# A change to a kernel

A Trainium2 kernel in raw Bass. Each change is traced through the code before it is run; then its result is given, and at the end why.

## The inputs

From the reference program:

~~~python
kernel_name = 'mk_conv_preact_d2_conv_nhwc64_r2_83c83b'
~~~

The reference program's inputs, by name, type and shape:

~~~text
x: float32 [32, 64, 32, 32]
L0_conv_qkv_w: float32 [64, 192]
L0_conv_qkv_b: float32 [192]
L0_conv_proj_w: float32 [64, 64]
L0_conv_proj_b: float32 [64]
L0_conv_meta_w1: float32 [2, 128]
L0_conv_meta_b1: float32 [128]
L0_conv_meta_w2: float32 [128, 4]
L0_conv_meta_b2: float32 [4]
L0_conv_tau: float32 [4]
L0_conv_ln1_g: float32 [64]
L0_conv_ln1_b: float32 [64]
L0_conv_ln2_g: float32 [64]
L0_conv_ln2_b: float32 [64]
L0_conv_ffn_w1: float32 [64, 256]
L0_conv_ffn_b1: float32 [256]
L0_conv_ffn_w2: float32 [256, 64]
L0_conv_ffn_b2: float32 [64]
L1_conv_conv_w: float32 [16, 64]
L1_conv_W1: float32 [448, 448]
L1_conv_b1: float32 [448]
L1_conv_W2: float32 [448, 448]
L1_conv_b2: float32 [448]
L1_conv_out_w: float32 [64, 7]
~~~

## The kernel

This version passes the check below. Parts that the changes do not touch are left out, as marked.

~~~python
from contextlib import ExitStack
import numpy as np
import concourse.bass as bass
from concourse import mybir
F32 = mybir.dt.float32
U32 = mybir.dt.uint32
ALU = mybir.AluOpType
ACT = mybir.ActivationFunctionType
X = mybir.AxisListType.X
B, C, H, W = 32, 64, 32, 32
PAIRS = B // 2
PIX = H * W
WS, SHIFT, HEADS = 8, 4, 4
DH = C // HEADS
TOK = WS * WS
UNITS = 2 * PAIRS
COLS = 512
WIN = 8
DUOS = 4 * UNITS
FFN = 4 * C
META = 128
NORM_FLOOR = 1e-18
HALVES = ((0, 64), (64, 128))
ACT_HEADS, POOL_HEADS = range(0, 3), range(3, 4)
EXP_LN = "natural_log_exp_and_others"
BLOCKS = 16
TOP = 6
OC = C // 10 + 1
INDIM = TOP * C + TOK
MT = INDIM // 4
OUTDIM = TOK * OC
def after(eng, sem, count, limit=None):
    if isinstance(count, int):
        if limit is not None:
            count = min(count, limit)
        if count <= 0:
            return
    eng.wait_ge(sem, count)
def there(index, limit):
    return not isinstance(index, int) or 0 <= index < limit
def build(nc, x, qkv_w, proj_w, meta_w1, meta_b1, meta_w2, meta_b2, tau, ffn_w1, ffn_b1, ffn_w2,
          conv_w, mlp_w1, mlp_b1, mlp_w2, mlp_b2, out_w, c_vecs, c_consts, c_rel, c_mask, c_iota,
          rec_dram, bias_dram, out):
    with ExitStack() as whole:
        def sb(stack, name, shape, dt=F32):
            return stack.enter_context(nc.sbuf_tensor(name, shape, dt))
        def ps(stack, name, shape):
            return stack.enter_context(nc.psum_tensor(name, shape, F32))
        def sem(stack, name):
            return stack.enter_context(nc.semaphore(name))
# ... lines 51 to 55 left out
        bq, bk, bv, proj_bias, g1, b1, g2, b2, ffn_bias = (vecs[:, n:n + 1] for n in range(9))
        mean_image = sb(whole, "mean_image_sb", [128, 128])[:, :]
        mean_group = sb(whole, "mean_group", [128, 128])
        def group_norm(stage, tag, src, dst, arrive, copy_out=None):
# ... lines 60 to 68 left out
            def columns(a):
                return a.rearrange("c (h w) -> c w h", w=W)
# ... lines 71 to 88 left out
            def tensor(eng, p, k):
                if there(p + 1, PAIRS):
                    after(eng, n["rowsum"], p + 2)
                    after(eng, n["centred"], p)
                    eng.matmul(mean_ps[1 - k][:, 0:W], mean_group[:, :], rowsum[:, 1 - k], start=True, stop=True)\
                       .then_inc(n["mean"], 1)
                if there(p - 1, PAIRS):
                    after(eng, n["sqsum"], p)
                    after(eng, n["ln"], p - 2)
                    eng.matmul(var_ps[1 - k][:, 0:W], mean_group[:, :], sqsum[:, 1 - k],
                               start=True, stop=True).then_inc(n["var"], 1)
            def scalar(eng, p, k):
                if there(p, PAIRS):
# ... lines 102 to 112 left out
            def pool(eng, p, k):
                if there(p, PAIRS):
                    after(eng, n["rstd"], p + 1)
                    after(eng, n["square"], p + 1)
                    v = dst[:, p].rearrange("c (h w) -> c h w", w=W)
                    eng.tensor_tensor(v, v, rstd[:, k].unsqueeze(1).broadcast_to([128, H, W]),
                                      ALU.mult).then_inc(n["normed"], 1)
            def run(eng, step, beside=lambda eng, i, k: None):
                def two(i):
                    for k in range(2):
                        step(eng, 2 * i + k, k)
                        beside(eng, i, k)
# ... lines 125 to 140 left out
        wq, wk, wv = (wqkv[:, n] for n in range(3))
        wp = sb(attention, "wp", [128, 128])
        bp = sb(attention, "bp", [128, 1])
        head_scale = sb(attention, "head_scale", [128, HEADS])
        bias_tab = sb(attention, "bias_tab", [128, 4, 2, HEADS, TOK])
        with ExitStack() as stage:
# ... lines 147 to 173 left out
            CHUNKS = TOK * TOK // COLS
            assert CHUNKS == PAIRS // 2
            def column(v):
                return v.rearrange("(c a) -> c a", a=1)
# ... lines 178 to 184 left out
            def x_arrives(eng, p, k):
                after(eng, x_in[k], ((p - k) // 2 + 1) * 32)
            n1, gn_run, gn_v, gn_t, gn_a, gn_p, _ = group_norm(stage, "gn1", xs, xs, x_arrives)
            def bias_tensor(pe, i, k):
                if k == 0:
                    after(pe, hid_ready, i)
                    if isinstance(i, int):
                        pe.wait_ge(w_in, 16 * len(loads))
                    pe.matmul(hid_ps[:, :], mw1[:, :], rel[:, i], start=True, stop=True)\
                      .then_inc(hid_ps_ready, 1)
                else:
                    after(pe, hid_ready, i + 1)
                    after(pe, bias_rows_ready, i)
                    pe.matmul(bias_ps[0:HEADS, :], mw2[:, :], hid[:, :], start=True, stop=True)\
                      .then_inc(bias_ps_ready, 1)
            def bias_scalar(act, i, k):
                if k == 0:
                    if isinstance(i, int):
                        act.wait_ge(w_in, 16 * len(loads))
                    after(act, hid_ps_ready, i + 1)
                    after(act, bias_ps_ready, i)
                    act.activation(hid[:, :], hid_ps[:, :], ACT.Relu, bias=mb1[:, 0:1]).then_inc(hid_ready, 1)
                else:
                    after(act, bias_ps_ready, i + 1)
                    act.activation(bias_rows[:, i], bias_ps[0:HEADS, :], ACT.Identity,
                                   bias=mb2[:, 0:1]).then_inc(bias_rows_ready, 1)
            with nc.Block() as block:
                @block.sync
                def _(sp):
                    def load_pair(i, k):
                        after(sp, x_in[k], 32 * i)
                        for a, (lo, hi) in enumerate(HALVES):
                            sp.dma_start(xs[lo:hi, 2 * i + k], x_pairs[a, :, 2 * i + k]).then_inc(x_in[k], 16)
                    sp.dma_start(consts[:, :], c_consts).then_inc(consts_in, 16)
                    load_pair(0, 0)
                    load_pair(0, 1)
                    with sp.Fori(1, PAIRS // 2) as i:
                        load_pair(i, 0)
                        load_pair(i, 1)
                    sp.wait_ge(bias_rows_ready, CHUNKS)
                    sp.dma_start(bias_dram, bias_rows[:, :, :].rearrange("h n m -> h (n m)")).then_inc(bias_out, 16)
                    sp.wait_ge(bias_out, 16)
                    for lo, hi in HALVES:
                        sp.dma_start(bias_q[lo:hi], bias_dram.rearrange("h (q k) -> q h k", k=TOK)).then_inc(bias_in, 16)
                @block.scalar
                def _(act):
                    act.preload_act_table_set(EXP_LN)
                    act.wait_ge(zeroed, 1)
                    for dst, src in loads:
                        act.dma_start(dst, src).then_inc(w_in, 16)
                    act.wait_ge(chain, 4)
                    gn_run(act, gn_a, beside=bias_scalar)
                @block.gpsimd
                def _(pool):
                    pool.memset(wqkv[:, :, :], 0.0)
                    pool.memset(wp[:, :], 0.0).then_inc(zeroed, 1)
                    gn_run(pool, gn_p)
                @block.vector
                def _(dve):
                    links = [0]
                    def link(ins):
                        links[0] += 1
                        ins.then_inc(chain, 1)
                        dve.wait_ge(chain, links[0])
                    link(dve.memset(eps[:, 0:1], 1e-5))
                    link(dve.memset(eps[:, 1:2], NORM_FLOOR))
                    dve.wait_ge(consts_in, 16)
                    link(dve.tensor_scalar(mean_image, sum_image, 1.0 / C, None, ALU.mult))
                    link(dve.tensor_scalar(mean_group[:, :], sum_image, 1.0 / (C * H), None, ALU.mult))
                    gn_run(dve, gn_v)
                    dve.wait_ge(w_in, 16 * len(loads))
                    link(dve.tensor_scalar(tau_sb[:, :], tau_sb[:, :], 0.01, None, ALU.max))
                    link(dve.reciprocal(tau_sb[:, :], tau_sb[:, :]))
                    link(dve.tensor_tensor(head_scale[:, :], tau_sb[:, :], delta, ALU.mult))
                    link(dve.tensor_reduce(small[:, 0:1], pw[:, :], X, ALU.add))
                    link(dve.tensor_scalar(small[:, 1:2], small[:, 0:1], -1.0 / C, None, ALU.mult))
                    for lo, hi in HALVES:
                        link(dve.tensor_scalar(wp[lo:hi, lo:hi], pw[lo:hi, :], small[lo:hi, 1:2], None, ALU.add))
                    dve.wait_ge(bp_mean, 1)
                    link(dve.tensor_tensor(bp[:, :], proj_bias, bp_ps[:, 0:1], ALU.subtract))
                    dve.wait_ge(bias_in, 32)
                    for kind in range(4):
                        for w in range(2):
                            last = dve.tensor_tensor(
                                bias_tab[:, kind, w], bias_q[:, :, :],
                                mask[:, kind, w].unsqueeze(1).broadcast_to([128, HEADS, TOK]), ALU.add)
                    link(last)
                @block.tensor
                def _(pe):
                    pe.wait_ge(chain, 4)
                    gn_run(pe, gn_t, beside=bias_tensor)
                    pe.matmul(bp_ps[:, 0:1], mean_image, proj_bias, start=True, stop=True).then_inc(bp_mean, 1)
        xu = xs[:, :, :].rearrange("c p (j n) -> c (p j) n", j=2)
        def gather_pieces(j):
            for wi in range(2):
                r = 16 * j + WS * wi + SHIFT
                rows = [(r, 0, WS)] if r + WS <= H else [(r, 0, H - r), (0, H - r, WS)]
                for r0, t0, t1 in rows:
                    yield r0, 4, wi, t0, t1, 0, 3, 0, 8
                    yield r0, 28, wi, t0, t1, 3, 4, 0, 4
                    yield r0, 0, wi, t0, t1, 3, 4, 4, 8
        def piece(image, windows, r0, c0, wi, t0, t1, w0, w1, x0, x1):
            img = image.rearrange("c (h w) -> c h w", w=W)[:, r0:r0 + t1 - t0, c0:c0 + (w1 - w0) * (x1 - x0)]
            win = windows.rearrange("c (i j y x) -> c i y j x", i=2, j=4, y=WS)[:, wi, t0:t1, w0:w1, x0:x1]
            return img.rearrange("c h (j x) -> c h j x", x=x1 - x0), win
        forward_loads = [(fw1[lo:hi, a], ffn_w1.rearrange("c (m h) -> c m h", m=2)) for a, (lo, hi) in enumerate(HALVES)]
        forward_loads += [(fw2_in[:, :, :], ffn_w2.rearrange("(m h) c -> h m c", m=2)), (fb1[:, :], ffn_b1)]
        with ExitStack() as stage:
            s = {k: sem(stage, k) for k in (
                "xw_ready", "q_ps_ready", "k_ps_ready", "q_ready", "q_sq_ready", "k_ready", "k_sq_ready",
                "q_norm_ps", "k_norm_ps", "q_ln", "k_ln", "q_rnorm", "k_rnorm", "q_spread", "k_scaled",
                "k_spread", "k_spread_b", "scaled", "xw_saved", "v_ps_ready", "v_spread", "heads_copied", "proj_ps", "centred",
                "var_ps_ready", "var_ln", "rstd_ready", "normed", "skip_ready",
                "scores", "biased", "row_max", "shifted", "exped", "row_sum", "row_recip", "probs",
                "probs_t", "probs_t_copied", "mixed")}
            xw = [sb(stage, f"xw{j}", [128, COLS]) for j in range(2)]
            q_sb, k_sb = ([sb(stage, f"{n}{j}", [128, COLS]) for j in range(2)] for n in ("q_sb", "k_sb"))
            q_sq, k_sq, rq, rk = (sb(stage, n, [128, COLS]) for n in ("q_sq", "k_sq", "rq", "rk"))
            qd = [sb(stage, f"qd{j}", [128, WIN, 2, TOK]) for j in range(2)]
            kx = [sb(stage, f"kx{j}", [128, WIN, HEADS, TOK]) for j in range(2)]
            vd = [sb(stage, f"vd{j}", [128, WIN, 4, 2 * DH]) for j in range(2)]
            sc = sb(stage, "sc", [128, 8, 2, HEADS, TOK])
            pt = [sb(stage, f"pt{k}", [128, 4, 128]) for k in range(2)]
            mx = sb(stage, "mx", [128, 2, 2 * HEADS])
            sm = sb(stage, "sm", [128, 2, 2 * HEADS])
            rs8 = sb(stage, "rs8", [128, 2, 2 * HEADS])
            ob, cc, csq, rs = (sb(stage, n, [128, COLS]) for n in ("ob", "cc", "csq", "rs"))
            s_ps = [ps(stage, f"s_ps{k}", [128, 2, HEADS, TOK]) for k in range(2)]
            t_ps = [ps(stage, f"t_ps{k}", [128, 4, 128]) for k in range(2)]
            o_ps = ps(stage, "o_ps", [128, COLS])
            qn_ps = ps(stage, "qn_ps", [128, COLS])
            kn_ps = ps(stage, "kn_ps", [128, COLS])
            vv_ps = ps(stage, "vv_ps", [128, COLS])
            zero = sem(stage, "zero")
            forward_zero = sem(stage, "forward_zero")
            def units(eng, slot):
                def both(i):
                    for j in range(2):
                        for q in range(4):
                            slot(eng, 2 * i + j, j, q, 8 * i + 4 * j + q)
                for i in (-1, 0, 1):
                    both(i)
                with eng.Fori(2, PAIRS - 1) as i:
                    both(i)
                for i in (PAIRS - 1, PAIRS, PAIRS + 1):
                    both(i)
            def tensor_slot(pe, u, j, q, g):
                n = g - 5
                if there(n, DUOS):
                    m = (q - 1) % 4
                    jn = j if q == 0 else 1 - j
                    after(pe, s["probs_t_copied"], n + 1)
                    if m == 0:
                        after(pe, s["v_spread"], u)
                        after(pe, s["heads_copied"], u - 1)
                    for w in range(2):
                        for a in range(2):
                            for hp in range(2):
                                at = 2 * a + hp
                                win = 2 * m + w
                                last = pe.matmul(
                                    o_ps[32 * at:32 * at + 32, TOK * win:TOK * (win + 1)],
                                    vd[jn][:, win, at], pt[(q + 1) % 2][:, 2 * w + hp, TOK * a:TOK * (a + 1)],
                                    start=True, stop=True)
                    last.then_inc(s["mixed"], 1)
                if q == 0 and there(u, UNITS):
                    after(pe, s["xw_ready"], u + 1)
                    after(pe, s["var_ln"], u - 2, UNITS)
                    for t in range(4):
                        last = pe.matmul(vv_ps[:, 128 * t:128 * (t + 1)], xw[j][:, 128 * t:128 * (t + 1)],
                                         wv, start=True, stop=True)
                    last.then_inc(s["v_ps_ready"], 1)
                if q == 1 and there(u + 2, UNITS):
                    after(pe, s["xw_ready"], u + 3)
                    after(pe, s["q_ln"], u + 2)
                    pe.matmul(qn_ps[:, :], wq, xw[j][:, :], start=True, stop=True).then_inc(s["q_ps_ready"], 1)
                    after(pe, s["k_ln"], u + 2)
                    pe.matmul(kn_ps[:, :], wk, xw[j][:, :], start=True, stop=True).then_inc(s["k_ps_ready"], 1)
                if q == 2 and there(u - 2, UNITS):
                    after(pe, s["q_sq_ready"], u + 3, UNITS)
                    after(pe, s["heads_copied"], u - 1)
                    pe.matmul(qn_ps[:, :], wp[:, :], ob[:, :], start=True, stop=True).then_inc(s["proj_ps"], 1)
                if q == 3 and there(u - 2, UNITS):
                    after(pe, s["v_spread"], u + 1, UNITS)
                    after(pe, s["centred"], u - 1)
                    pe.matmul(vv_ps[:, :], mean_image, csq[:, :], start=True, stop=True)\
                      .then_inc(s["var_ps_ready"], 1)
                if q == 3 and there(u + 2, UNITS):
                    after(pe, s["q_sq_ready"], u + 3)
                    after(pe, s["centred"], u - 1)
                    pe.matmul(qn_ps[:, :], sum_head, q_sq[:, :], start=True, stop=True).then_inc(s["q_norm_ps"], 1)
                n = g - 3
                if there(n, DUOS):
                    after(pe, s["probs"], n + 1)
                    after(pe, s["probs_t_copied"], n - 1)
                    for w in range(2):
                        for hp in range(2):
                            last = pe.transpose(
                                t_ps[(q + 1) % 2][:, 2 * w + hp],
                                sc[:, (4 * j + q - 3) % 8, w, 2 * hp:2 * hp + 2].rearrange("c h k -> c (h k)"),
                                ident)
                    last.then_inc(s["probs_t"], 1)
                n = g + 1
                if there(n, DUOS):
                    m = (q + 1) % 4
                    jn = j if q < 3 else 1 - j
                    after(pe, s["biased"], n - 1)
                    if m == 0:
                        after(pe, s["q_spread"], u + 2)
                        after(pe, s["k_spread"], u + 2)
                        after(pe, s["k_spread_b"], u + 2)
                    for w in range(2):
                        last = pe.matmul(s_ps[(q + 1) % 2][:, w], qd[jn][:, 2 * m + w],
                                         kx[jn][:, 2 * m + w], start=True, stop=True)
                    last.then_inc(s["scores"], 1)
                if q == 2 and there(u + 2, UNITS):
                    after(pe, s["k_sq_ready"], u + 3)
                    pe.matmul(kn_ps[:, :], sum_head, k_sq[:, :], start=True, stop=True).then_inc(s["k_norm_ps"], 1)
            def spread_keys(eng, put, u, j, heads, done):
                after(eng, s["k_scaled"], u + 2)
                after(eng, s["scores"], 4 * u)
                for h in heads:
                    last = put(kx[1 - j][:, :, h], k_sb[1 - j][:, :].rearrange("c (w k) -> c w k", k=TOK), h)
                last.then_inc(s[done], 1)
            def scalar_slot(act, u, j, q, g):
                n = g - 4
                if there(n, DUOS):
                    after(act, s["probs_t"], n + 1)
                    after(act, s["mixed"], n - 1)
                    act.activation(pt[q % 2][:, :, :], t_ps[q % 2][:, :, :], ACT.Copy)\
                       .then_inc(s["probs_t_copied"], 1)
                n = g - 1
                if there(n, DUOS):
                    after(act, s["shifted"], n + 1)
                    t = sc[:, (4 * j + q - 1) % 8]
                    act.activation(t, t, ACT.Exp).then_inc(s["exped"], 1)
                if q == 0 and there(u - 2, UNITS):
                    after(act, s["mixed"], 4 * u - 4)
                    after(act, s["proj_ps"], u - 2)
                    act.activation(ob[:, :], o_ps[:, :], ACT.Identity, bias=bv).then_inc(s["heads_copied"], 1)
                if q == 0 and there(u + 1, UNITS):
                    after(act, s["q_norm_ps"], u + 2)
                    after(act, s["q_spread"], u + 1)
                    act.activation(rq[:, :], qn_ps[:, :], ACT.Ln, bias=eps[:, 1:2]).then_inc(s["q_ln"], 1)
                    after(act, s["k_norm_ps"], u + 2)
                    after(act, s["k_scaled"], u + 1)
                    act.activation(rk[:, :], kn_ps[:, :], ACT.Ln, bias=eps[:, 1:2]).then_inc(s["k_ln"], 1)
                    act.wait_ge(s["q_ln"], u + 2)
                    act.activation(rq[:, :], rq[:, :], ACT.Exp, scale=-0.5).then_inc(s["q_rnorm"], 1)
                    act.wait_ge(s["k_ln"], u + 2)
                    act.activation(rk[:, :], rk[:, :], ACT.Exp, scale=-0.5).then_inc(s["k_rnorm"], 1)
                if q == 1 and there(u + 2, UNITS):
                    after(act, s["q_ps_ready"], u + 3)
                    after(act, s["q_spread"], u + 1)
                    act.activation(q_sb[j][:, :], qn_ps[:, :], ACT.Identity, bias=bq).then_inc(s["q_ready"], 1)
                    after(act, s["k_ps_ready"], u + 3)
                    after(act, s["k_spread"], u + 1)
                    after(act, s["k_spread_b"], u + 1)
                    act.activation(k_sb[j][:, :], kn_ps[:, :], ACT.Identity, bias=bk).then_inc(s["k_ready"], 1)
                    after(act, s["q_norm_ps"], u + 2)
                    act.activation(q_sq[:, :], qn_ps[:, :], ACT.Square, bias=bq).then_inc(s["q_sq_ready"], 1)
                if q == 2 and there(u - 2, UNITS):
                    after(act, s["proj_ps"], u - 1)
                    after(act, s["var_ps_ready"], u - 2)
                    act.activation(csq[:, :], qn_ps[:, :], ACT.Square, bias=bp[:, 0:1])
                    after(act, s["normed"], u - 2)
                    act.activation(cc[:, :], qn_ps[:, :], ACT.Identity, bias=bp[:, 0:1]).then_inc(s["centred"], 1)
                if q == 2 and there(u + 1, UNITS):
                    spread_keys(act, lambda out, keys, h: act.activation(
                        out, keys, ACT.Identity, scale=head_scale[:, h:h + 1]), u, j, ACT_HEADS, "k_spread")
                if q == 3 and there(u + 1, UNITS):
                    after(act, s["xw_ready"], u + 3 if j == 1 else u + 2, UNITS)
                    act.activation(xu[:, u + 1], xw[1 - j][:, :], ACT.Identity, bias=b1).then_inc(s["xw_saved"], 1)
                if q == 3 and there(u - 2, UNITS):
                    after(act, s["var_ps_ready"], u - 1)
                    after(act, s["normed"], u - 2)
                    act.activation(rs[:, :], vv_ps[:, :], ACT.Ln, bias=eps[:, 0:1]).then_inc(s["var_ln"], 1)
                    act.wait_ge(s["var_ln"], u - 1)
                    act.activation(rs[:, :], rs[:, :], ACT.Exp, scale=-0.5).then_inc(s["rstd_ready"], 1)
            def vector_slot(dve, u, j, q, g):
                n = g - 1
                if there(g, DUOS):
                    kind = 2 * (j == 1 and q // 2 == 1) + q % 2
                    after(dve, s["scores"], g + 1)
                    after(dve, s["probs_t"], g - 7)
                    dve.tensor_tensor(sc[:, 4 * j + q], s_ps[q % 2][:, :, :, :], bias_tab[:, kind], ALU.add)\
                       .then_inc(s["biased"], 1)
                if q == 0 and there(u + 2, UNITS):
                    after(dve, s["v_ps_ready"], u + 1)
                    after(dve, s["xw_saved"], u + 1)
                    pair = (u + 2) // 2 if isinstance(u, int) else (u - j) // 2 + 1
                    for pc in gather_pieces(j):
                        img, win = piece(xs[:, pair], xw[j][:, :], *pc)
                        last = dve.tensor_copy(win, img)
                    last.then_inc(s["xw_ready"], 1)
                if there(n, DUOS):
                    after(dve, s["exped"], n + 1)
                    after(dve, s["row_recip"], n - 1)
                    dve.tensor_reduce(sm[:, (q - 1) % 2], sc[:, (4 * j + q - 1) % 8].rearrange("c w h k -> c (w h) k"),
                                      X, ALU.add).then_inc(s["row_sum"], 1)
                if there(g, DUOS):
                    dve.wait_ge(s["biased"], g + 1)
                    after(dve, s["shifted"], g - 1)
                    dve.tensor_reduce(mx[:, q % 2], sc[:, 4 * j + q].rearrange("c w h k -> c (w h) k"), X, ALU.max)\
                       .then_inc(s["row_max"], 1)
                if there(n, DUOS):
                    dve.wait_ge(s["row_sum"], n + 1)
                    after(dve, s["probs"], n - 1)
                    dve.reciprocal(rs8[:, (q - 1) % 2], sm[:, (q - 1) % 2]).then_inc(s["row_recip"], 1)
                if q == 0 and there(u - 3, UNITS):
                    after(dve, s["rstd_ready"], u - 2)
                    dve.tensor_tensor(cc[:, :], cc[:, :], rs[:, :], ALU.mult).then_inc(s["scaled"], 1)
                if q == 0 and there(u - 3, UNITS):
                    after(dve, s["xw_saved"], u - 2)
                    dve.wait_ge(s["scaled"], u - 2)
                    dve.scalar_tensor_tensor(xu[:, u - 3], cc[:, :], g1, xu[:, u - 3], ALU.mult, ALU.add)\
                       .then_inc(s["normed"], 1)
                if q == 1 and there(u, UNITS):
                    after(dve, s["v_ps_ready"], u + 1)
                    after(dve, s["mixed"], 4 * u - 4)
                    vps = vv_ps[:, :].rearrange("c (t a d) -> c t a d", t=4, a=4)
                    for par in range(2):
                        for h2 in range(2):
                            last = dve.tensor_copy(
                                vd[j][64 * h2:64 * h2 + 64, par:WIN:2, :, DH * h2:DH * (h2 + 1)],
                                vps[64 * par:64 * par + 64, :, :, DH * h2:DH * (h2 + 1)])
                    last.then_inc(s["v_spread"], 1)
                if q == 1 and there(u + 1, UNITS):
                    after(dve, s["k_ready"], u + 2)
                    after(dve, s["k_sq_ready"], u + 2)
                    after(dve, s["k_rnorm"], u + 2)
                    dve.tensor_tensor(k_sb[1 - j][:, :], k_sb[1 - j][:, :], rk[:, :], ALU.mult).then_inc(s["k_scaled"], 1)
                    after(dve, s["q_ready"], u + 2)
                    after(dve, s["q_rnorm"], u + 2)
                    after(dve, s["scores"], 4 * u)
                    for a, (lo, hi) in enumerate(HALVES):
                        last = dve.tensor_tensor(qd[1 - j][lo:hi, :, a],
                                                 q_sb[1 - j][lo:hi, :].rearrange("c (w k) -> c w k", k=TOK),
                                                 rq[lo:hi, :].rearrange("c (w k) -> c w k", k=TOK), ALU.mult)
                    last.then_inc(s["q_spread"], 1)
            def pool_slot(pool, u, j, q, g):
                n = g - 2
                if there(n, DUOS):
                    after(pool, s["row_recip"], n + 1)
                    t = sc[:, (4 * j + q - 2) % 8].rearrange("c w h k -> c (w h) k")
                    pool.tensor_tensor(t, t, rs8[:, q % 2].unsqueeze(2).broadcast_to([128, 2 * HEADS, TOK]),
                                       ALU.mult).then_inc(s["probs"], 1)
                if there(g, DUOS):
                    after(pool, s["row_max"], g + 1)
                    t = sc[:, 4 * j + q].rearrange("c w h k -> c (w h) k")
                    pool.tensor_tensor(t, t, mx[:, q % 2].unsqueeze(2).broadcast_to([128, 2 * HEADS, TOK]),
                                       ALU.subtract).then_inc(s["shifted"], 1)
                if q == 1 and there(u + 2, UNITS):
                    after(pool, s["k_ready"], u + 3)
                    after(pool, s["k_norm_ps"], u + 2)
                    pool.tensor_tensor(k_sq[:, :], k_sb[j][:, :], k_sb[j][:, :], ALU.mult).then_inc(s["k_sq_ready"], 1)
                if q == 2 and there(u + 1, UNITS):
                    spread_keys(pool, lambda out, keys, h: pool.tensor_tensor(
                        out, keys, head_scale[:, h:h + 1].unsqueeze(2).broadcast_to([128, WIN, TOK]), ALU.mult),
                        u, j, POOL_HEADS, "k_spread_b")
            with nc.Block() as block:
                @block.tensor
                def _(pe):
                    pe.wait_ge(zero, 2)
                    units(pe, tensor_slot)
                @block.scalar
                def _(act):
                    act.preload_act_table_set(EXP_LN)
                    act.wait_ge(zero, 2)
                    units(act, scalar_slot)
                @block.vector
                def _(dve):
                    dve.memset(qd[0][:, :, :, :], 0.0)
                    dve.memset(qd[1][:, :, :, :], 0.0).then_inc(zero, 1)
                    dve.wait_ge(zero, 2)
                    units(dve, vector_slot)
                @block.sync
                def _(sp):
                    sp.wait_ge(forward_zero, 1)
                    for dst, src in forward_loads:
                        sp.dma_start(dst, src).then_inc(forward_in, 16)
                @block.gpsimd
                def _(pool):
                    pool.memset(fw1[:, :, :, :], 0.0).then_inc(forward_zero, 1)
                    pool.memset(vd[0][:, :, :, :], 0.0)
                    pool.memset(vd[1][:, :, :, :], 0.0).then_inc(zero, 1)
                    units(pool, pool_slot)
        attention.close()
        x1 = sb(whole, "x1", [128, PAIRS, PIX])
        with ExitStack() as stage:
# ... lines 575 to 577 left out
            FORWARD_LINKS = 4
# ... lines 579 to 590 left out
            def steps(eng, step):
                def four(i):
                    for k in range(4):
                        step(eng, 4 * i + k, k)
                four(0)
                four(1)
                with eng.Fori(2, UNITS // 4 - 1) as i:
                    four(i)
                four(UNITS // 4 - 1)
                four(UNITS // 4)
            def tensor_step(pe, u, k):
                if there(u, UNITS):
                    for m in range(4):
                        after(pe, s["gelu"], 4 * u - 3 + m)
                        pe.matmul(h_ps[m][:, :], fw1[:, m % 2, m // 2], xu[:, u], start=True, stop=True).then_inc(s["hid_ps"], 1)
                if there(u - 1, UNITS):
                    after(pe, s["centred"], u - 2)
                    if isinstance(u, int) and u == 1:
                        pe.wait_ge(s["chain"], FORWARD_LINKS)
                    for m in range(4):
# ... lines 611 to 615 left out
                if there(u - 2, UNITS):
                    after(pe, s["centred"], u - 1)
                    after(pe, s["ln"], u - 3)
                    pe.matmul(v_ps[k % 2][:, :], mean_image, csq[:, k % 2], start=True, stop=True)\
                      .then_inc(s["var_ps"], 1)
            def scalar_step(act, u, k):
                if there(u, UNITS):
                    for m in range(4):
                        after(act, s["hid_ps"], 4 * u + m + 1)
                        after(act, s["out_ps"], u - 1)
                        act.activation(hs[:, k % 2, m], h_ps[m][:, :], ACT.Gelu, bias=fb1[:, m // 2:m // 2 + 1])\
                           .then_inc(s["gelu"], 1)
                if there(u - 1, UNITS):
                    after(act, s["out_ps"], u)
                    after(act, s["update"], u - 4)
                    act.activation(cc[:, (k - 1) % 4], c_ps[(k - 1) % 2][:, :], ACT.Identity, bias=fb2[:, 0:1])
                    after(act, s["var_ps"], u - 2)
                    act.activation(csq[:, (k - 1) % 2], c_ps[(k - 1) % 2][:, :], ACT.Square, bias=fb2[:, 0:1])\
                       .then_inc(s["centred"], 1)
                if k % 2 == 1 and there(u - 3, UNITS):
# ... lines 636 to 645 left out
            def vector_step(dve, u, k):
                if k % 2 == 1 and there(u - 3, UNITS):
# ... lines 648 to 651 left out
                    for d in (3, 2):
                        dve.wait_ge(s["normed"], u - d + 1)
                        after(dve, s["skipped"], u - d - 1)
                        dve.scalar_tensor_tensor(upd[:, (k - d) % 2], cc[:, (k - d) % 4], g2, xu[:, u - d],
                                                 ALU.mult, ALU.add).then_inc(s["update"], 1)
                    pair = (u - 3) // 2 if isinstance(u, int) else (u - k) // 2 + (k - 3) // 2
                    kp = ((k - 3) // 2) % 2
# ... lines 659 to 668 left out
            def sync_pair(sp, p, k):
                after(sp, s["skipped"], 2 * p - 2)
                for a, (lo, hi) in enumerate(HALVES):
                    sp.dma_start(xr[lo:hi, k], x_pairs[a, :, p]).then_inc(x_back[k], 16)
            def pool_pair(pool, i, k):
                after(pool, x_back[k], 32 * (i + 1))
                pool.tensor_tensor(xr[:, k], xr[:, k], b2.broadcast_to([128, PIX]), ALU.add).then_inc(s["x_biased"], 1)
            def in_pairs(eng, step, n=PAIRS // 2):
                step(0)
                with eng.Fori(1, n) as i:
                    step(i)
            with nc.Block() as block:
                @block.sync
                def _(sp):
                    in_pairs(sp, lambda i: (sync_pair(sp, 2 * i, 0), sync_pair(sp, 2 * i + 1, 1)))
                @block.gpsimd
                def _(pool):
                    in_pairs(pool, lambda i: (pool_pair(pool, i, 0), pool_pair(pool, i, 1)))
                @block.vector
                def _(dve):
                    links = [0]
                    def link(ins):
                        links[0] += 1
                        ins.then_inc(s["chain"], 1)
                        dve.wait_ge(s["chain"], links[0])
                    dve.wait_ge(forward_in, 16 * len(forward_loads))
                    link(dve.tensor_reduce(fsum[:, :, 0], fw2_in[:, :, :], X, ALU.add))
                    link(dve.tensor_scalar(fsum[:, :, 1], fsum[:, :, 0], -1.0 / C, None, ALU.mult))
                    link(dve.tensor_tensor(fw2[:, :, :], fw2_in[:, :, :],
                                           fsum[:, :, 1].unsqueeze(2).broadcast_to([128, 2, C]), ALU.add))
                    dve.wait_ge(s["b2_mean"], 1)
                    link(dve.tensor_tensor(fb2[:, :], ffn_bias, c_ps[0][:, 0:1], ALU.subtract))
                    steps(dve, vector_step)
                @block.tensor
                def _(pe):
                    pe.wait_ge(forward_in, 16 * len(forward_loads))
                    pe.matmul(c_ps[0][:, 0:1], mean_image, ffn_bias, start=True, stop=True)\
                      .then_inc(s["b2_mean"], 1)
                    steps(pe, tensor_step)
                @block.scalar
                def _(act):
                    act.wait_ge(forward_in, 16 * len(forward_loads))
                    act.wait_ge(s["chain"], FORWARD_LINKS)
                    steps(act, scalar_step)
# ... lines 713 to 716 left out
        with ExitStack() as stage:
            s = {k: sem(stage, "y_" + k) for k in ("w_in", "zero", "turned", "turn_copied")}
            TURN = 128 + 4
# ... lines 720 to 724 left out
            def blocks(k, gp):
                return ynow[:, k, 128 * gp:128 * (gp + 1)]
# ... lines 727 to 739 left out
            def tensor_turn(pe, p, k):
                gn_t(pe, p, k)
                m = p - 2
                if not there(m, PAIRS):
                    return
                after(pe, n2["normed"], m + 1)
                for b in range(4):
                    after(pe, s["turn_copied"], 4 * m - 3 + b)
                    for c in range(2):
                        last = pe.matmul(turn_ps[b][:, c], blocks(k, 2 * b + c), turn[:, 2 * b + c],
                                         start=True, stop=True)
                    last.then_inc(s["turned"], 1)
            def scalar_turn(act, p, k):
                gn_a(act, p, k)
                m = p - 2
                if not there(m, PAIRS):
                    return
                for b in range(4):
                    after(act, s["turned"], 4 * m + 1 + b)
                    act.activation(yt[:, m, 2 * b:2 * b + 2], turn_ps[b][:, :, 0:128], ACT.Copy)
                    act.activation(raw_scores[:, m, 2 * b:2 * b + 2], turn_ps[b][:, :, 128:TURN], ACT.Copy)\
                       .then_inc(s["turn_copied"], 1)
            with nc.Block() as block:
                @block.sync
                def _(sp):
                    for lo, hi in HALVES:
                        sp.dma_start(cw_in[lo:hi, :], conv_w).then_inc(s["w_in"], 16)
                @block.gpsimd
                def _(pool):
                    pool.memset(turn[:, :, :], 0.0).then_inc(s["zero"], 1)
                    pool.wait_ge(s["zero"], 1)
                    pool.wait_ge(s["w_in"], 32)
                    pool.tensor_copy(turn[:, :, 0:128], ident.unsqueeze(1).broadcast_to([128, 8, 128]))\
                        .then_inc(s["zero"], 1)
                    for a, (lo, hi) in enumerate(HALVES):
                        pool.wait_ge(s["zero"], 2 + a)
                        pool.tensor_copy(
                            turn[lo:hi, :, 128:TURN].rearrange("c g (b a) -> c g b a", a=2)[:, :, :, a],
                            cw_in[lo:hi, :].rearrange("c (g b) -> c g b", b=2)).then_inc(s["zero"], 1)
                    gn_run(pool, pool_scale)
                @block.vector
                def _(dve):
                    gn_run(dve, gn_v)
                @block.scalar
                def _(act):
                    act.preload_act_table_set(EXP_LN)
                    gn_run(act, scalar_turn)
                @block.tensor
                def _(pe):
                    pe.wait_ge(s["zero"], 4)
                    gn_run(pe, tensor_turn)
        with ExitStack() as stage:
# ... lines 792 to 826 left out
            PROJ = 3
            with nc.Block() as block:
                @block.sync
                def _(sp):
                    sp.wait_ge(s["zero"], 3)
                    for dst, src in loads:
                        sp.dma_start(dst, src).then_inc(s["w_in"], 16)
                    for t in range(4):
                        sp.wait_ge(s["rec"], t + 1)
                        sp.dma_start(rec_dram[128 * t:128 * (t + 1), :], rec[:, t]).then_inc(s["rec_out"], 16)
                    sp.wait_ge(s["rec_out"], 64)
                    sp.wait_ge(s["gathered"], 8)
                    for a in range(2):
                        sp.dma_start(grid[OC * a:OC * (a + 1)].rearrange("o p (g l) -> o (p g) l", l=TOK),
                                     rec_dram[256 * a:256 * (a + 1)].rearrange("r (o l) -> o r l", l=TOK))\
                          .then_inc(rec_in, 16)
                    out_pairs = out.rearrange("(a p) c h w -> a c p (h w)", a=2)
                    def store(p):
                        sp.wait_ge(s["added"], 2 * p + 2)
                        for a, (lo, hi) in enumerate(HALVES):
                            sp.dma_start(out_pairs[a, :, p], x1[lo:hi, p]).then_inc(s["stored"], 16)
                    store(0)
                    with sp.Fori(1, PAIRS) as p:
                        store(p)
                    sp.wait_ge(s["stored"], 32 * PAIRS)
                @block.gpsimd
                def _(pool):
                    pool.memset(ow[:, :], 0.0).then_inc(s["zero"], 1)
                    pool.memset(one[:, :], 1.0).then_inc(s["zero"], 1)
                    pool.memset(st_t[:, :, :], 0.0)
                    pool.memset(r[:, :, :, :, :], 0.0).then_inc(s["zero"], 1)
# ... lines 858 to 860 left out
                    def link(ins):
                        links[0] += 1
                        ins.then_inc(s["pick"], 1)
                        dve.wait_ge(s["pick"], links[0])
# ... lines 865 to 927 left out
                    def add(p):
                        for half in range(2):
                            dve.wait_ge(s["mixed"], 2 * p + half + 1)
                            v = x1[:, p, COLS * half:COLS * (half + 1)]
                            dve.tensor_tensor(v, v, psb[4 + half][:, :], ALU.add).then_inc(s["added"], 1)
# ... lines 933 to 936 left out
                def _(act):
                    act.preload_act_table_set(EXP_LN)
                    for t in range(2):
                        act.wait_ge(s["rows"], t + 1)
                        act.activation(e[:, 2 * t:2 * t + 2], psb[t][:, 0:128].rearrange("c (b l) -> c b l", b=2),
                                       ACT.Exp).then_inc(s["exped"], 1)
                    act.wait_ge(s["w_in"], 16 * len(loads))
                    for m in range(4):
                        for a in range(2):
                            act.wait_ge(s["hid_ps"], 2 * m + a + 1)
                            act.activation(hid[:, m, 256 * a:256 * (a + 1)], psb[4 * a + m][0:MT, 0:256], ACT.Relu,
                                           bias=mb[:, m:m + 1]).then_inc(s["hid"], 1)
                @block.tensor
                def _(pe):
# ... lines 951 to 984 left out
                    for m in range(4):
# ... lines 986 to 990 left out
                        for a in range(2):
                            pe.matmul(psb[4 * a + m][0:MT, 0:256], w1s[:, cols], st_t[:, a],
                                      start=False, stop=True).then_inc(s["hid_ps"], 1)
                    pe.wait_ge(s["hid"], 8)
                    for t in range(4):
# ... lines 996 to 1003 left out
                    def mix(p):
                        for half in range(2):
                            after(pe, s["added"], 2 * p - 1 + half)
                            for y in range(2):
                                blk = grid[:, p].rearrange("o (y x h w) -> o y h x w", y=4, x=4, h=8)[:, 2 * half + y]
                                last = pe.matmul(psb[4 + half][:, 256 * y:256 * (y + 1)], ow[:, :], blk,
                                                 start=True, stop=True)
                            last.then_inc(s["mixed"], 1)
# ... lines 1012 to 1014 left out
N_PICK = 3 + 1 + 1 + 1 + (1 + 2 * (TOP - 1)) + 1 + 3 + 1
def shape_constants():
# ... lines 1017 to 1026 left out
    for kind in range(4):
        for w in range(2):
# ... lines 1029 to 1033 left out
            mask[:, kind, w] = np.tile(np.where(differ, -100.0, 0.0), (2, 1))
    iota = np.tile(np.arange(TOK, dtype=np.float32), (128, 1))
# ... lines 1036 to 1038 left out
_VECTORS = ["qkv_b", "proj_b", "ln1_g", "ln1_b", "ln2_g", "ln2_b", "ffn_b2"]
_L1 = ["conv_w", "W1", "b1", "W2", "b2", "out_w"]
_INS = ["x"] + [f"L0_conv_{n}" for n in _L0] + [f"L1_conv_{n}" for n in _L1]
def kernel(**inputs):
# ... lines 1043 to 1050 left out
    vectors = np.ascontiguousarray(np.tile(vectors, (2, 1)))
# ... lines 1052 to 1055 left out
    for name, a in (given | {"c_vecs": vectors} | shape_constants()).items():
        arrays[f"in_{name}_dram"] = a
        args.append(nc.dram_tensor(f"in_{name}_dram", a.shape, mybir.dt.from_np(a.dtype), kind="ExternalInput").ap())
    args.append(nc.dram_tensor("rec_scratch", (512, OUTDIM), F32, kind="Internal").ap())
    args.append(nc.dram_tensor("bias_scratch", (HEADS, TOK * TOK), F32, kind="Internal").ap())
    args.append(nc.dram_tensor("out_0_dram", (B, C, H, W), F32, kind="ExternalOutput").ap())
# ... lines 1062 to 1065 left out
~~~

## The check

Each version is built for the chip and then run in the instruction-level simulator with its race detector on. The run must end, and the outputs must be finite and agree with the reference within bounds. A version can fail by a data race, a semaphore race, a deadlock, NaN or inf, wrong values, a read of memory that it has not written, or a refusal by the build. The simulator fills memory that was never written with NaN and refuses most reads of bytes that still belong to an earlier tile.

## Change 1, to the kernel above

~~~diff
--- before.py
+++ after.py
@@ -329,6 +329,13 @@
                 for i in (PAIRS - 1, PAIRS, PAIRS + 1):
                     both(i)
             def tensor_slot(pe, u, j, q, g):
+                if q == 0 and there(u, UNITS):
+                    after(pe, s["xw_ready"], u + 1)
+                    after(pe, s["var_ln"], u - 2, UNITS)
+                    for t in range(4):
+                        last = pe.matmul(vv_ps[:, 128 * t:128 * (t + 1)], xw[j][:, 128 * t:128 * (t + 1)],
+                                         wv, start=True, stop=True)
+                    last.then_inc(s["v_ps_ready"], 1)
                 n = g - 5
                 if there(n, DUOS):
                     m = (q - 1) % 4
@@ -347,13 +354,6 @@
                                     vd[jn][:, win, at], pt[(q + 1) % 2][:, 2 * w + hp, TOK * a:TOK * (a + 1)],
                                     start=True, stop=True)
                     last.then_inc(s["mixed"], 1)
-                if q == 0 and there(u, UNITS):
-                    after(pe, s["xw_ready"], u + 1)
-                    after(pe, s["var_ln"], u - 2, UNITS)
-                    for t in range(4):
-                        last = pe.matmul(vv_ps[:, 128 * t:128 * (t + 1)], xw[j][:, 128 * t:128 * (t + 1)],
-                                         wv, start=True, stop=True)
-                    last.then_inc(s["v_ps_ready"], 1)
                 if q == 1 and there(u + 2, UNITS):
                     after(pe, s["xw_ready"], u + 3)
                     after(pe, s["q_ln"], u + 2)
@@ -452,15 +452,15 @@
                 if q == 2 and there(u + 1, UNITS):
                     spread_keys(act, lambda out, keys, h: act.activation(
                         out, keys, ACT.Identity, scale=head_scale[:, h:h + 1]), u, j, ACT_HEADS, "k_spread")
-                if q == 3 and there(u + 1, UNITS):
-                    after(act, s["xw_ready"], u + 3 if j == 1 else u + 2, UNITS)
-                    act.activation(xu[:, u + 1], xw[1 - j][:, :], ACT.Identity, bias=b1).then_inc(s["xw_saved"], 1)
                 if q == 3 and there(u - 2, UNITS):
                     after(act, s["var_ps_ready"], u - 1)
                     after(act, s["normed"], u - 2)
                     act.activation(rs[:, :], vv_ps[:, :], ACT.Ln, bias=eps[:, 0:1]).then_inc(s["var_ln"], 1)
                     act.wait_ge(s["var_ln"], u - 1)
                     act.activation(rs[:, :], rs[:, :], ACT.Exp, scale=-0.5).then_inc(s["rstd_ready"], 1)
+                if q == 3 and there(u + 1, UNITS):
+                    after(act, s["xw_ready"], u + 3 if j == 1 else u + 2, UNITS)
+                    act.activation(xu[:, u + 1], xw[1 - j][:, :], ACT.Identity, bias=b1).then_inc(s["xw_saved"], 1)
             def vector_slot(dve, u, j, q, g):
                 n = g - 1
                 if there(g, DUOS):
@@ -469,6 +469,11 @@
                     after(dve, s["probs_t"], g - 7)
                     dve.tensor_tensor(sc[:, 4 * j + q], s_ps[q % 2][:, :, :, :], bias_tab[:, kind], ALU.add)\
                        .then_inc(s["biased"], 1)
+                if there(g, DUOS):
+                    dve.wait_ge(s["biased"], g + 1)
+                    after(dve, s["shifted"], g - 1)
+                    dve.tensor_reduce(mx[:, q % 2], sc[:, 4 * j + q].rearrange("c w h k -> c (w h) k"), X, ALU.max)\
+                       .then_inc(s["row_max"], 1)
                 if q == 0 and there(u + 2, UNITS):
                     after(dve, s["v_ps_ready"], u + 1)
                     after(dve, s["xw_saved"], u + 1)
@@ -482,11 +487,6 @@
                     after(dve, s["row_recip"], n - 1)
                     dve.tensor_reduce(sm[:, (q - 1) % 2], sc[:, (4 * j + q - 1) % 8].rearrange("c w h k -> c (w h) k"),
                                       X, ALU.add).then_inc(s["row_sum"], 1)
-                if there(g, DUOS):
-                    dve.wait_ge(s["biased"], g + 1)
-                    after(dve, s["shifted"], g - 1)
-                    dve.tensor_reduce(mx[:, q % 2], sc[:, 4 * j + q].rearrange("c w h k -> c (w h) k"), X, ALU.max)\
-                       .then_inc(s["row_max"], 1)
                 if there(n, DUOS):
                     dve.wait_ge(s["row_sum"], n + 1)
                     after(dve, s["probs"], n - 1)
@@ -499,7 +499,7 @@
                     dve.wait_ge(s["scaled"], u - 2)
                     dve.scalar_tensor_tensor(xu[:, u - 3], cc[:, :], g1, xu[:, u - 3], ALU.mult, ALU.add)\
                        .then_inc(s["normed"], 1)
-                if q == 1 and there(u, UNITS):
+                if q == 2 and there(u, UNITS):
                     after(dve, s["v_ps_ready"], u + 1)
                     after(dve, s["mixed"], 4 * u - 4)
                     vps = vv_ps[:, :].rearrange("c (t a d) -> c t a d", t=4, a=4)
@@ -529,6 +529,10 @@
                     t = sc[:, (4 * j + q - 2) % 8].rearrange("c w h k -> c (w h) k")
                     pool.tensor_tensor(t, t, rs8[:, q % 2].unsqueeze(2).broadcast_to([128, 2 * HEADS, TOK]),
                                        ALU.mult).then_inc(s["probs"], 1)
+                if q == 2 and there(u + 1, UNITS):
+                    spread_keys(pool, lambda out, keys, h: pool.tensor_tensor(
+                        out, keys, head_scale[:, h:h + 1].unsqueeze(2).broadcast_to([128, WIN, TOK]), ALU.mult),
+                        u, j, POOL_HEADS, "k_spread_b")
                 if there(g, DUOS):
                     after(pool, s["row_max"], g + 1)
                     t = sc[:, 4 * j + q].rearrange("c w h k -> c (w h) k")
@@ -538,10 +542,6 @@
                     after(pool, s["k_ready"], u + 3)
                     after(pool, s["k_norm_ps"], u + 2)
                     pool.tensor_tensor(k_sq[:, :], k_sb[j][:, :], k_sb[j][:, :], ALU.mult).then_inc(s["k_sq_ready"], 1)
-                if q == 2 and there(u + 1, UNITS):
-                    spread_keys(pool, lambda out, keys, h: pool.tensor_tensor(
-                        out, keys, head_scale[:, h:h + 1].unsqueeze(2).broadcast_to([128, WIN, TOK]), ALU.mult),
-                        u, j, POOL_HEADS, "k_spread_b")
             with nc.Block() as block:
                 @block.tensor
                 def _(pe):
~~~

### Trace

1. The hunks in order:
- PE: the V matmul (reads `xw[j]`, `wv`; writes `vv_ps`; increments `v_ps_ready`) moves ahead of the `mixed` matmuls in slot q==0.
- ACT, q==3: `Ln`/`Exp` into `rs` (`var_ln`, `rstd_ready`) now precedes the `xu` save (`xw_saved`).
- DVE: `row_max` (reads `sc`, writes `mx`) moves ahead of the gather and `row_sum`.
- DVE: the `vv_ps` to `vd[j]` spread (`v_spread`) moves from q==1 to q==2.
- Pool, q==2: `spread_keys` (writes `kx`, increments `k_spread_b`) now precedes `shifted`.

2. V ahead of `mixed`. Its waits are `xw_ready >= u+1` and `var_ln >= u-2`. The gather of unit u is in DVE slot 4(u-2). `var_ln` u-2 comes from ACT slot 4u-1, whose copy of n=4u-5 needs `mixed >= 4u-6`, given by PE by slot 4u-2. No cycle. `o_ps`, `vd` and `pt` are not touched by V, so the swap alone creates no overlap.

3. ACT swap. `rs` needs `var_ps_ready >= u-1` from PE slot 4u+3, and `normed >= u-2` from DVE slot 4u. The PE matmul needs `v_spread >= u+1`, now DVE slot 4u+2, and `centred >= u-1`, ACT slot 4u+2. DVE slot 4u+2 needs `exped` 4u+2, issued early in ACT slot 4u+2. Everything points backward. The delayed `xw_saved` is consumed in DVE slot 4u+4, so no cycle closes.

4. `row_max` early. For g=5: `biased >= 6` is incremented just before it, and `shifted >= 4` covers the last reader of `mx[:, 1]`, which is g=3. `sc` slot 5 is then changed by Pool only after `row_max >= 6`. Closed by those waits.

5. Pool swap. In slot 6 (u=1) it waits `k_scaled >= 3` (DVE slot 5) and `scores >= 4` (PE slot 3). `shifted` of g=6 comes later, while ACT's exp in slot 6 needs only `shifted >= 6`, from g=5. It holds.

6. `v_spread` moved to q==2. First consumer side: `mixed` n=4u runs in PE slot 4u+5 behind `after(pe, s["v_spread"], u)` with its own u one larger, so it still sees `vd` written. The zeroing of `vd` precedes it through `zero >= 2`. Reuse of `vd[j]` waits `mixed >= 4u-4`, covering unit u-2's duos.

7. The other side is the write after read on `vv_ps`: does V(u) wait for the spread of unit u-1 to finish reading? V carries no `v_spread` wait. In the middle, u=3: PE slot 11 (u=2, q=3) ran `after(pe, s["v_spread"], u + 1, UNITS)`, count 3, before V(3). Spread(2) is covered. The same line covers later units through 31. For u=1 and u=2 that block is skipped, since `there(u - 2, UNITS)` is false at u=0 and u=1.

8. u=1: V(1) is in PE slot 4, waiting `xw_ready >= 2`, incremented by the gather at u=-1; `var_ln` count -1 returns at once. `mixed` has n=-1 and is absent. Before it, PE slot 3 waits:
- `q_sq_ready >= 3`: ACT slot 1.
- `probs >= 1`: Pool slot 2, from `row_recip >= 1` in DVE slot 1.
- `biased >= 3`: the first instruction of DVE slot 2.
- `q_spread >= 2`: DVE slot 1.
- `k_spread >= 2`: ACT slot 2, from `k_scaled` and `exped` of n=1.
- `k_spread_b >= 2`: Pool slot 2, likewise from `k_scaled`.

Spread(0) now stands at the end of DVE slot 2, after `biased`, `row_max`, `row_sum` and `row_recip`. None of the counts above is incremented after it. Before the change spread(0) stood ahead of the q==1 `q_spread` on the same DVE queue, so `q_spread >= 2` carried the order; that link is lost.

9. u=2 as a second test. V(2) is in PE slot 8. Slot 7 waits `biased >= 7` (start of DVE slot 6), `probs >= 5` (`row_recip` of n=4, DVE slot 5), `q_spread >= 3` (DVE slot 5), `k_spread` and `k_spread_b` 3 (from `k_scaled`, DVE slot 5). Slot 5 waits only `v_spread >= 1`. `xw_ready >= 4` comes from DVE slot 4. Spread(1), at the end of DVE slot 6, needs count 2, and nothing before V(2) asks for it. The same hole is open.

10. Does the DVE side order itself against V(1)? Spread(0) waits `v_ps_ready >= 1`, which V(0) meets. It can be reading all columns of `vv_ps` while V(1) writes them. Same bank, same quadrants: the Trainium skill's PSUM page says a TensorE write and a VectorE read of one bank and quadrant at once is a collision that the hardware does not arbitrate.

11. Weighing: the four other moves close and no cycle was found. The missing order between V(1) and spread(0), again V(2) and spread(1), exists whatever the timing, so the race detector should flag it on `vv_ps`. Wrong values in `vd` would be only a timing-dependent consequence. The forecast is a data race in the prologue.

Verdict before the run: it fails with a data race (chance of passing: 4 in 100).

### Result

The version failed with a data race.

~~~text
PsumBankConflict: PSUM bank conflict (core 0): PE WRITE(vv_ps) and the earlier DVE READ(vv_ps) both use PSUM bank 7, partitions 0-31, and nothing orders them: the earlier instruction is DVE instruction #109 and engine PE is only synchronized with DVE instructions through #104.
Prior Instruction I-1988 : DVE TensorCopy out=[dt.float32@vd0_set+65552:[[1024, 64], [256, 4], [32, 4], [1, 16]]] in=[dt.float32@vv_ps_set+16:[[512, 64], [32, 16], [1, 16]]] 
Current Instruction I-627 :  PE Matmult wait:S[xw_ready]>=2 out=[dt.float32@vv_ps_set:[[512, 128], [1, 128]]] in=[dt.float32@wqkv_set+256:[[384, 128], [1, 128]], dt.float32@xw1_set:[[512, 128], [1, 128]]] start_tensor_calc=True stop_tensor_calc=True tile_size=(128, 128) tile_position=(0, 0) 
~~~

## Trying a fix

Step 8 found this fault. PE's `Matmult` waiting `xw_ready>=2` is V(1); DVE instruction #109 is the `TensorCopy` of spread(0), reading `vv_ps` in bank 7. PE is synchronized only through #104. Step 9's V(2) needs the same `v_spread` wait.

~~~diff
--- before.py
+++ after.py
@@ -333,4 +333,5 @@
                     after(pe, s["xw_ready"], u + 1)
                     after(pe, s["var_ln"], u - 2, UNITS)
+                    after(pe, s["v_spread"], u)
                     for t in range(4):
                         last = pe.matmul(vv_ps[:, 128 * t:128 * (t + 1)], xw[j][:, 128 * t:128 * (t + 1)],
~~~

Count u is reached when spread(u-1) ends, so V(u) can no longer overwrite `vv_ps` under that read; at u=0 the helper returns. The new risk is a cycle. Spread(u-1) stands in DVE slot 4u-2 and needs `v_ps_ready >= u`, `mixed >= 4u-8` and `scores >= 4u-1`, all issued by PE before slot 4u. The moves of the change stay. A second hidden race is the remaining doubt. Chance of passing: 94 in 100.

The patched version passed the check.

The pass confirms that `after(pe, s["v_spread"], u)` orders V(1) and V(2) behind the spreads of units 0 and 1 and closes no cycle; the patched version was not run on a chip. It cures the fault and keeps every move. From unit 3 on the wait adds nothing, since the `var_ps` block already asks for that count. In units 1 and 2 it gives up the faulty overlap of V(u) with spread(u-1), and PE's later instructions stand behind the same wait.

## Why change 1 failed

The rule that decides the case is the message's and that of the Trainium skill's PSUM page: a TensorE write and a VectorE read of one bank and quadrant must be ordered. V's own waits ask for the gather and, for later units, `var_ln`, never for the previous spread. Before the change, the spread stood ahead of `q_spread` on the DVE queue, so PE's wait for `q_spread` supplied that. By that page an overlap on a chip raises an error and mostly gives wrong reads, so the results of a run on a chip could be wrong.

The trace in hindsight. Steps 8 and 9 decided it, and they hold. The result confirms the pair of step 8.

One false number: step 5, "`scores >= 4` (PE slot 3)". Scores are issued for n = g + 1, so count 4 (n = 3) comes from PE slot 2; the conclusion stands.

The pair of step 9 agrees with the code but was not run to a report; the patched version closes it with count 2. The pass also agrees with steps 2 to 5, which found no fault in the other moves. No step rested on left-out lines.

To carry over. When a read moves later on its engine's queue, list which increments behind it used to carry its completion to the next writer of the same bytes or, in PSUM, of the same bank and quadrant, and recheck the first units by hand, where guarded blocks skip the wait that covers the steady state.
